# A change to a kernel

A Trainium2 kernel in raw Bass. Each change is traced through the code before it is run; then its result is given, and at the end why.

## The inputs

From the reference program:

~~~python
kernel_name = 'mk_seq_postln_d1_jaxref_r8_ff2d49'
_drawn_inputs = setup_inputs
def setup_inputs(seed: int=0):
    np.random.seed(seed)
    _w = jnp.asarray
    def _L0_attn_setup():
        import jax, jax.numpy as jnp
        import numpy as np
        B, S, D = (2, 256, 256)
        H, G = (16, 4)
        HD = D // H
        KV = HD * G
        key = jax.random.key(seed)
        ks = jax.random.split(key, 5)
        scale = 1.0 / np.sqrt(D)
        return {'x': jax.random.normal(ks[0], (B, S, D), dtype=jnp.float32), 'Wqkv': jax.random.normal(ks[1], (D, D + 2 * KV), dtype=jnp.float32) * scale, 'bqkv': jax.random.normal(ks[2], (D + 2 * KV,), dtype=jnp.float32) * 0.01, 'Wout': jax.random.normal(ks[3], (D, D), dtype=jnp.float32) * scale, 'bout': jax.random.normal(ks[4], (D,), dtype=jnp.float32) * 0.01}
    _L0_attn_in = _L0_attn_setup()
    def _L0_ffn_setup():
        import jax, jax.numpy as jnp
        import numpy as np
        GROUP_SIZE = 64
        def ternary_quant(w_fp32, g=GROUP_SIZE):
            w = w_fp32.astype(jnp.bfloat16)
            w_g = w.reshape(-1, g)
            scale = jnp.clip(jnp.mean(jnp.abs(w_g), axis=-1, keepdims=True), 1e-08, None)
            q = jnp.clip(jnp.round(w_g / scale), -1, 1)
            w_hat = (q * scale).reshape(w.shape)
            return w + jax.lax.stop_gradient(w_hat - w)
        def rms_norm(x):
            eps = jnp.finfo(x.dtype).eps.astype(jnp.float32)
            xf = x.astype(jnp.float32)
            inv = jax.lax.rsqrt(jnp.mean(xf * xf, axis=-1, keepdims=True) + eps)
            return (xf * inv).astype(x.dtype)
        key = jax.random.key(seed)
        k1, k2, k3 = jax.random.split(key, 3)
        B, S, D = (2, 256, 256)
        H = 4 * D
        x = jax.random.normal(k1, (B, S, D), dtype=jnp.float32).astype(jnp.bfloat16)
        w_gate_up = jax.random.normal(k2, (2 * H, D), dtype=jnp.float32) * 0.02
        w_proj = jax.random.normal(k3, (D, H), dtype=jnp.float32) * 0.02
        return {'x': x, 'w_gate_up': w_gate_up, 'w_proj': w_proj}
    _L0_ffn_in = _L0_ffn_setup()
    _d = {'L0_attn_x': _L0_attn_in['x'], 'L0_attn_Wqkv': _L0_attn_in['Wqkv'], 'L0_attn_bqkv': _L0_attn_in['bqkv'], 'L0_attn_Wout': _L0_attn_in['Wout'], 'L0_attn_bout': _L0_attn_in['bout'], 'L0_ffn_w_gate_up': _L0_ffn_in['w_gate_up'], 'L0_ffn_w_proj': _L0_ffn_in['w_proj']}
    _x0 = _d['L0_attn_x']
    _d['L0_attn_x'] = jax.random.normal(jax.random.fold_in(jax.random.key(seed), 1), (16, 256, 256), dtype=_x0.dtype)
    del _x0
    return _d
def setup_inputs(seed=0):
    import zlib
    import numpy as np
    out = dict(_drawn_inputs(seed))
    spreads = {}
    factors = {'L0_attn_bqkv': 5.485, 'L0_attn_bout': 5.462}
    for name, (base, spread) in spreads.items():
        noise = np.random.default_rng([zlib.crc32(name.encode()), seed]).standard_normal(out[name].shape)
        drawn = base * np.exp(spread * noise) if base else spread * noise
        out[name] = jnp.asarray(drawn.astype(out[name].dtype))
    for name, factor in factors.items():
        out[name] = (out[name] * factor).astype(out[name].dtype)
    return out
~~~

## The kernel

This version passes the check below. Parts that the changes do not touch are left out, as marked.

~~~python
from contextlib import ExitStack
import concourse.bass as bass
from concourse import mybir
ALU = mybir.AluOpType
ACT = mybir.ActivationFunctionType
AX = mybir.AxisListType
F32 = mybir.dt.float32
F32R = mybir.dt.float32r
BF16 = mybir.dt.bfloat16
P = 128
B, S, D = 16, 256, 256
H, G, HD = 16, 4, 16
KV = G * HD
F = 4 * D
TT = S // P
DT = D // P
FT = F // P
Q_GROUP = 64
BLOCK = 32
LN_EPS = 1e-5
RMS_EPS = 2.0 ** -23
SLOTS = 8
LOAD_X = 0
X_T = 1
PROJ_Q = 2
PROJ_K = 4
SAVE_Q = 2
STACK_QK = 3
STACK_REST = 8
MAX0 = 9
PROJ_V = 7
SHIFT_T = (13, 17)
EXP0 = 15
PV0 = 16
PV_NORM = (20, 24)
LOAD_RES = 22
ADD_BOUT = 24
PROJ_O = 26
LN1_APPLY = 28
X1_T = 29
FFN0 = 31
DOWN0 = 33
Y_COPY = 40
TWO_BANKS = SLOTS * (B - 1) + EXP0 + SLOTS
SUM_SQ = 40
LN2_STATS = 42
LN2_APPLY = 48
STORE = 50
X_HIGH = 1
Q_COPY = 2
Q_LOW = 2
V_COPY = 7
SHIFT_SPLIT = (13, 17)
O_ADD = 26
# ... lines 55 to 61 left out
MEAN_SQ = 40
INV = 40
RSTD2 = 44
SHORT_ORDER = ("max0", "q", "max1", "sq", "k", "shift0", "o", "shift1", "v", "x", "x1")
SHORT_OFFSET = {"v": PROJ_V, "x": X_T, "q": PROJ_Q, "shift0": SHIFT_T[0], "shift1": SHIFT_T[1],
                "o": PROJ_O, "k": PROJ_K, "x1": X1_T, "sq": SUM_SQ}
SHORT_USES = [(m, name) for m in range(SLOTS) for name in SHORT_ORDER
              if name not in SHORT_OFFSET or SHORT_OFFSET[name] % SLOTS == m]
BANK_TABLE = {0: {"max0": 2, "max1": 1, "sq": 0},
              1: {"max0": 0, "max1": 2, "x": 0, "shift1": 1},
              2: {"max0": 2, "max1": 0, "q": 1, "o": 2},
              3: {"max0": 2, "max1": 1},
              4: {"max0": 0, "max1": 2, "k": 1},
              5: {"max0": 2, "max1": 1, "shift0": 0, "x1": 2},
              6: {"max0": 0, "max1": 1},
              7: {"max0": 0, "max1": 1, "v": 0}}
BANK = {(m, name): BANK_TABLE[m][name] for m, name in SHORT_USES}
W_READ = (1, 2, 3, 5, 8, 10, 12, 14, 16, 18, 20, 22)
W_MAKE = 1
W_TURN = (5, 8, 9, 10, 12, 14, 16, 18, 20, 22, 24, 26)
W_LATER = 9
CLOCK_FROM, CLOCK_TO = 2, 30
W_POOL_FROM = 4
LAST = SLOTS * B + STORE
LATE = SLOTS * (B + 1)
LOOP_FROM, BODY = 64, 2 * SLOTS
LOOPS = (SLOTS * B - LOOP_FROM) // BODY
def first_head(c):
    return 8 * (c // 4) + c % 4
def quadrant(g, i):
    return 2 * (g % 2) + i
class Step:
    def __init__(self, b, s, it):
        self.b, self.s, self.it = b, s, it
        self.par = b % 2
    def count(self, per, extra):
        v = per * self.b + extra
        assert self.it is None or v > 0
        return v if self.it is None else self.it * (2 * per) + v
    def count2(self, per, extra):
        v = per * (self.b // 2) + extra
        assert self.it is None or v > 0
        return v if self.it is None else self.it * per + v
    def seq(self):
        return self.b if self.it is None else self.it * 2 + self.b
class Slot:
    def __init__(self, t, it=None):
        self.t, self.it = t, it
    def once(self, offset):
        if (self.t - offset) % SLOTS:
            return None
        return self.chunk(offset)
    def chunk(self, offset):
        b, s = divmod(self.t - offset, SLOTS)
        if self.it is None and not 0 <= b < B:
            return None
        return Step(b, s, self.it)
def wait(eng, sem, value):
    if isinstance(value, int):
        if value > 0:
            eng.wait_ge(sem, value)
    else:
        eng.wait_ge(sem, value)
def run_slots(eng, slot):
    for t in range(LOOP_FROM):
        slot(Slot(t))
    with eng.Fori(0, LOOPS) as it:
        for t in range(BODY):
            slot(Slot(LOOP_FROM + t, it))
    for t in range(LOOP_FROM + BODY * LOOPS, LAST):
        slot(Slot(t))
def keys(n):
    if n.it is None and n.t == PROJ_Q:
        return Step(0, 0, None)
    st = n.once(PROJ_K)
    return st if st and (st.it is not None or st.b) else None
def late(n):
    return n.it is None and n.t >= LATE
def sums_on_dve(st):
    return st.it is None and st.b == B - 1
def previous_use(slot, position, uses):
    for back in range(slot.t + 1):
        earlier = Slot(slot.t - back, slot.it)
        for use in sorted(uses, key=lambda u: -u[1]):
            st = earlier.once(use[0])
            if st and (back or use[1] < position):
                return st, use
    return None
def postln_layer(nc, x, Wqkv, bqkv, Wout, bout, w_gate_up, w_proj, out):
    ctx = ExitStack()
    with ctx:
        def sb(name, shape, dt=F32):
            return ctx.enter_context(nc.sbuf_tensor(name, shape, dt))
        def ps(name, shape, dt=F32):
            return ctx.enter_context(nc.psum_tensor(name, shape, dt))
        def sem(name):
            return ctx.enter_context(nc.semaphore(name))
        NGU = 2 * F // P
        wgu_raw = sb("wgu_raw", [P, NGU, D])
        wp_raw = sb("wp_raw", [P, DT, F])
        PW = 2 * D
        PG = PW // Q_GROUP
# ... lines 164 to 171 left out
        wpT = sb("wpT", [P, FT, D], F32R)
        wqkv = sb("wqkv", [P, DT, D + 2 * KV])
        wo = sb("wo", [P, DT, D])
        bq = sb("bq", [P, DT])
        bq_s = sb("bq_s", [P, DT])
        bkv = sb("bkv", [2 * KV, 1])
        bo = sb("bo", [P, D])
        ident = sb("ident", [P, P])
        ident_bf = sb("ident_bf", [P, P], BF16)
        ones = sb("ones", [P, 1])
# ... lines 182 to 187 left out
        q_p = sb("q_p", [P, 2, DT, S], F32R)
        kv_f = sb("kv_f", [2 * KV, S])
        k_p = sb("k_p", [KV, 2, S], F32R)
        q_dram = nc.dram_tensor("q_dram", [2, 2, D, S], F32)
        k_dram = nc.dram_tensor("k_dram", [2, 2, KV, S], F32)
        SROWS = 4 * HD
        PAD = SROWS + 1
        XROWS = PAD + 2
        q_st = sb("q_st", [XROWS, 2, H, S], F32R)
        k_st = sb("k_st", [XROWS, 2, G, S], F32R)
        v_ones = sb("v_ones", [P, 2, TT, G, 2 * HD])
        row_max = sb("row_max", [P, 2, H * TT])
        shift_p = [[sb(f"shift{h}_{n}", [H * TT // 2, P], F32R) for n in ("hi", "lo")] for h in range(2)]
        probs = sb("probs", [P, SLOTS, TT, 2, S])
        NB = S // BLOCK
        pvT = sb("pvT", [P, 2 * S])
        den_r = sb("den_r", [P, 2 * NB])
        attB = sb("attB", [P, S])
        attT = sb("attT", [P, DT, S])
        res = sb("res", [P, 2, TT, D])
        r1 = sb("r1", [P, TT, D])
# ... lines 209 to 230 left out
        down_ps = ps("down_ps", [P, TT, D])
        pv_ps = ps("pv_ps", [P, 2, S])
        short_ps = [ps(f"short{i}_ps", [P, TT * S]) for i in range(3)]
        def short(n, name):
            if name == "k" and n.it is None and n.t == PROJ_Q:
                return short_ps[BANK[X_T, "x"]]
            return short_ps[BANK[SHORT_OFFSET.get(name, n.t) % SLOTS, name]]
# ... lines 238 to 240 left out
        q_zeros = [sem(f"q_zeros{i}") for i in range(2)]
        w_act, w_red, w_dve, w_tr, w_ev = sem("w_act"), sem("w_red"), sem("w_dve"), sem("w_tr"), sem("w_ev")
        w_pool = sem("w_pool")
        wo_loaded = sem("wo_loaded")
# ... lines 245 to 248 left out
        q_made, q_read, q_copied, q_lo = sem("q_made"), sem("q_read"), sem("q_copied"), sem("q_lo")
        k_made, k_copied, k_lo = sem("k_made"), sem("k_copied"), sem("k_lo")
        v_made, v_copied = sem("v_made"), sem("v_copied")
        q_saved = [sem(f"q_saved{i}") for i in range(2)]
# ... lines 253 to 260 left out
        pv_done, pv_turned = sem("pv_done"), sem("pv_turned")
        den_done, att_done, att_turned = sem("den_done"), sem("att_done"), sem("att_turned")
        bout_added, o_made = sem("bout_added"), sem("o_made")
        r1_done, bn1_done, var1_done, ve1_done, rstd1_done, x1_done = (
            sem("r1_done"), sem("bn1_done"), sem("var1_done"), sem("ve1_done"), sem("rstd1_done"), sem("x1_done"))
# ... lines 266 to 280 left out
                           wguT[:, :, r * P:(r + 2) * P]))
        for k in range(0, FT, 2):
            pieces.append((wp_raw[:, :, k * P:(k + 2) * P],
                           w_proj.rearrange("(t p) d -> p t d", p=P)[:, :, k * P:(k + 2) * P], [r * 2 * P + a * P for a in range(2) for r in range(DT)],
                           wpT[:, k:k + 2, :]))
        turn_banks = (ffn_ps, down_ps)
        def alternate(n, st):
            return n.it is None and n.t >= TWO_BANKS and st.s % 2 == 1
        def gate_up_bank(n, st, half):
            return exp_ps[:, half, 0:S] if alternate(n, st) else ffn_ps[:, half, :]
        def piece(n, later):
            return W_READ.index(n.t - later) if n.it is None and n.t - later in W_READ else None
        def turned_piece(n, later):
            return W_TURN.index(n.t - later) if n.it is None and n.t - later in W_TURN else None
        def w_dve_count(c):
            return 3 * min(c, W_POOL_FROM) + max(c - W_POOL_FROM, 0)
        def w_pool_count(c):
            return 2 * min(c, W_POOL_FROM) + 4 * max(c - W_POOL_FROM, 0)
        block = ctx.enter_context(nc.Block())
        @block.sync
        def _(sp):
            sp.dma_start(xn[:, 0], x[0].rearrange("(t p) d -> p t d", p=P)).then_inc(x_loaded[0], 16)
            sp.dma_start(xn[:, 1], x[1].rearrange("(t p) d -> p t d", p=P)).then_inc(x_loaded[1], 16)
            for c in range(W_LATER):
                sp.dma_start(pieces[c][0], pieces[c][1]).then_inc(w_loaded[c], 16)
            def sp_wait(semaphore, value):
                wait(sp, semaphore, value)
                if not isinstance(value, int):
                    sp.sem_inc(sp_waited, 1)
            def stack_queries(st, half):
                for c in range(4):
                    sp.dma_start(
                        q_st[c * HD:(c + 1) * HD, st.par, half * H // 2:(half + 1) * H // 2].bitcast(F32),
                        q_dram[st.par, c // 2, half * D // 2:(half + 1) * D // 2].rearrange("(h d) t -> d h t", d=HD)
                    ).then_inc(q_stacked[half][st.par], 16)
            def stack_keys(st):
                sp_wait(k_saved[st.par], st.count2(16, 16))
                for c in range(4):
                    sp.dma_start(
                        k_st[c * HD:(c + 1) * HD, st.par].bitcast(F32),
                        k_dram[st.par, c % 2].rearrange("(g d) t -> d g t", d=HD)).then_inc(k_stacked[st.par], 16)
            def slot(n):
                if st := keys(n):
                    sp_wait(k_lo, st.count(1, 1))
                    sp_wait(k_stacked[st.par], st.count2(64, 0))
                    sp.dma_start(k_dram[st.par].rearrange("a p t -> p a t"), k_p[:].bitcast(F32)
                                 ).then_inc(k_saved[st.par], 16)
                if st := n.once(LOAD_RES):
                    sp_wait(r1_done, st.count(1, -1))
                    sp.dma_start(res[:, st.par], x[st.seq()].rearrange("(t p) d -> p t d", p=P)
                                 ).then_inc(res_loaded[st.par], 16)
                if st := n.once(STACK_QK):
                    sp_wait(q_saved[st.par], st.count2(16, 16))
                    sp_wait(exp_scored, st.count(8, -12))
                    if st.it is None and st.b == 0:
                        stack_keys(st)
                    stack_queries(st, 0)
                    if st.it is None and st.b == 0:
                        stack_queries(st, 1)
                if n.it is None and n.t == STACK_QK + 1:
                    for g in range(G):
                        for i in range(2):
                            at, row = BLOCK * quadrant(g, i) + HD * (g // 2), HD * (g + 4 * i)
                            sp.dma_start(wo[at:at + HD], Wout.rearrange("(h r) n -> r h n", h=2)[row:row + HD]
                                         ).then_inc(wo_loaded, 16)
                    sp.dma_start(bo[:], bout.partition_broadcast(P)).then_inc(wo_loaded, 16)
                    for c in range(W_LATER, len(pieces)):
                        sp.dma_start(pieces[c][0], pieces[c][1]).then_inc(w_loaded[c], 16)
                if st := n.once(SAVE_Q):
                    sp_wait(q_lo, st.count(1, 1))
                    sp_wait(q_stacked[0][st.par], st.count2(64, 0))
                    sp_wait(q_stacked[1][st.par], st.count2(64, 0))
                    sp.dma_start(q_dram[st.par].rearrange("a (m p) t -> p a m t", p=P), q_p[:].bitcast(F32)
                                 ).then_inc(q_saved[st.par], 16)
                if (st := n.once(LOAD_X)) and not (st.it is None and st.b < 2):
                    sp_wait(xT_made, st.count(1, -1))
                    sp.dma_start(xn[:, st.par], x[st.seq()].rearrange("(t p) d -> p t d", p=P)
                                 ).then_inc(x_loaded[st.par], 16)
                if st := n.once(STORE):
                    sp_wait(y_done, st.count(TT, TT))
                    sp.dma_start(out[st.seq()].rearrange("(t p) d -> p t d", p=P), y_out[st.par]
                                 ).then_inc(stored[st.par], 16)
                if (st := n.once(STACK_REST)) and not (st.it is None and st.b == 0):
                    sp_wait(exp_scored, st.count(8, -8))
                    stack_keys(st)
                    stack_queries(st, 1)
                for half in range(2):
                    if st := n.once(SHIFT_T[half]):
                        sp_wait(shift_split, st.count(2, half + 1))
                        for part in range(2):
                            sp.dma_start(
                                q_st[PAD + part:PAD + part + 1, st.par, half * H // 2:(half + 1) * H // 2, :]
                                .bitcast(F32), shift_p[half][part][:].bitcast(F32)).then_inc(shift_loaded[half], 16)
# ... lines 374 to 377 left out
        def _(pe):
            def products(dst, lhs, rhs, start=True, stop=True):
                pairs = list(zip(lhs, rhs))
                for i, (a, b) in enumerate(pairs):
                    last = pe.matmul(dst, a, b, start=start and i == 0, stop=stop and i == len(pairs) - 1)
                return last
            pe.wait_ge(consts_made, 3)
            def turn_weights(c):
                pe.wait_ge(w_pool, w_pool_count(c + 1))
                if c >= 2:
                    pe.wait_ge(w_ev, c - 1)
                flat = w_hat[:, c % 4].rearrange("p g e -> p (g e)")
                for i, at in enumerate(pieces[c][2]):
                    last = pe.transpose(turn_banks[c % 2][:].rearrange("p a b -> p (a b)").bitcast(BF16)[:, i * P:(i + 1) * P],
                                        flat[:, at:at + P], ident_bf[:])
                last.then_inc(w_tr, 1)
            released_by = {"v": (v_copied, 1, 1), "x": (xT_copied, 1, 1), "q": (q_read, 1, 1), "shift0": (shift_split, 2, 1),
                           "shift1": (shift_split, 2, 2),
                           "o": (r1_done, 1, 1), "k": (k_copied, 1, 1), "x1": (x1T_lo, 1, 1),
                           "sq": (ms_done, 1, 1)}
            short_users = [[] for _ in short_ps]
# ... lines 399 to 405 left out
            def use_short(n, name):
                if found := previous_use(n, SHORT_ORDER.index(name), short_users[BANK[n.t % SLOTS, name]]):
                    st, (_, _, released, per, extra) = found
                    wait(pe, released, st.count(per, extra))
                return short(n, name)
            def max_scores(n, st, i):
                if i == 0 and st.s == 0:
                    wait(pe, k_stacked[st.par], st.count2(64, 64))
                if i == 0 and st.s % 4 == 0:
                    wait(pe, q_stacked[st.s // 4][st.par], st.count2(64, 64))
                bank = use_short(n, f"max{i}")
                head = first_head(st.s) + 4 * i
                for t in range(TT):
                    last = pe.matmul(bank[:, t * S:(t + 1) * S], q_st[0:PAD, st.par, head, t * P:(t + 1) * P],
                                     k_st[0:PAD, st.par, st.s % 4, :], start=True, stop=True)
                last.then_inc(max_scored, 1)
            def exp_scores(st):
                wait(pe, shift_loaded[st.s // 4], st.count(32, 32))
                wait(pe, exp_done, st.count(8, st.s))
                for t in range(TT):
                    last = pe.matmul(exp_ps[:, t, :], k_st[:, st.par, st.s % 4, t * P:(t + 1) * P],
                                     q_st[:, st.par, first_head(st.s):first_head(st.s) + 5:4, :], start=True, stop=True)
                last.then_inc(exp_scored, 1)
            def gate_up(n, st):
                wait(pe, x1T_hi, st.count(1, 1))
                if st.it is None and st.b == 0 and st.s == 0:
                    pe.wait_ge(w_ev, len(pieces))
                if alternate(n, st) and n.t - SLOTS < TWO_BANKS and st.s == 1:
                    wait(pe, exp_done, SLOTS * B)
                wait(pe, h_done, st.count(8, st.s - 1 if n.it is None and n.t > TWO_BANKS else st.s))
                for a in range(2):
                    if a:
                        wait(pe, x1T_lo, st.count(1, 1))
                    for half in range(2):
                        c = half * F + st.s * P
                        first = a == 0 and (half == 0 or alternate(n, st))
                        for k in range(DT):
                            last = pe.matmul(gate_up_bank(n, st, half), wguT[:, k, c:c + P], x1T[a][:, st.par, k, :],
                                             start=first and k == 0, stop=a == 1 and k == DT - 1,
                                             skip_group_check=True)
                last.then_inc(ffn_made, 1)
            def down(st):
                wait(pe, h_lo, st.count(8, st.s + 1))
                wait(pe, h_hi, st.count(8, st.s + 1))
                if st.s == 0:
                    wait(pe, y_copied, st.count(1, 0))
                for t in range(TT):
                    for a in range(2):
                        last = pe.matmul(down_ps[:, t, :], h_p[a][:, st.s % 4, t * P:(t + 1) * P], wpT[:, st.s, :],
                                         start=(st.s == 0 and t == 0 and a == 0), stop=(st.s == FT - 1 and a == 1),
                                         skip_group_check=True)
                last.then_inc(down_done, 1)
            def times_v(st):
# ... lines 459 to 470 left out
            def turn(bank, src, done):
                for i, blk in enumerate(src):
                    last = pe.transpose(bank[:, i * P:(i + 1) * P], blk, ident[:])
                last.then_inc(done, 1)
            def turn_maxima(bank, st, half):
                wait(pe, max_taken, st.count(16, 8 * half + 8))
                pe.transpose(bank[0:H * TT // 2, 0:P], row_max[:, st.par, half * H:(half + 1) * H], ident[:]
                             ).then_inc(shift_turned, 1)
            def keep_clock(n, count):
                if n.it is not None or not CLOCK_FROM <= n.t < CLOCK_TO:
                    return
                turned = sum(at < n.t for at in W_TURN)
                if turned:
                    pe.wait_ge(w_ev, turned - 1)
                for _ in range(count):
                    pe.matmul(turn_banks[turned % 2][:, 0, 0:P], ident[:], ident[:], start=True, stop=True)
            def slot(n):
                if st := n.chunk(FFN0):
# ... lines 489 to 510 left out
                if st := n.once(SUM_SQ):
                    bank = use_short(n, "sq")
                    wait(pe, h_summed, st.count(FT - 1, FT - 1))
                    for t in range(TT):
                        last = pe.matmul(bank[:, t:t + 1], sq_sum[:, st.par, t * P:(t + 1) * P], ones[:],
                                         start=True, stop=True)
                    last.then_inc(sq_summed, 1)
                if st := keys(n):
                    bank = use_short(n, "k") if n.t > PROJ_Q else short(n, "k")
                    last = products(bank[:, 0:S], [wqkv[:, k, D:] for k in range(DT)],
# ... lines 521 to 525 left out
                if st := n.once(PROJ_O):
                    bank = use_short(n, "o")
                    wait(pe, att_turned, st.count(2, 2))
                    if st.it is None and st.b == 0:
                        pe.wait_ge(wo_loaded, 16 * (2 * G + 1))
                    for t in range(TT):
                        last = products(bank[:, t * D:(t + 1) * D], [attT[:, m, t * P:(t + 1) * P] for m in range(DT)],
                                        [wo[:, m, :] for m in range(DT)])
                    last.then_inc(o_made, 1)
                if st := n.once(SHIFT_T[1]):
                    bank = use_short(n, "shift1")
                    turn_maxima(bank, st, 1)
                keep_clock(n, 2)
                if st := n.once(PROJ_V):
                    bank = use_short(n, "v")
                    wait(pe, k_copied, st.count(1, 1))
                    turn(bank, [kv_f[:, t * P:(t + 1) * P] for t in range(TT)], v_made)
                keep_clock(n, 2)
                if st := n.chunk(DOWN0):
                    down(st)
                if st := n.once(X_T):
                    bank = use_short(n, "x")
                    wait(pe, x_loaded[st.par], st.count2(16, 16))
                    turn(bank, [xn[:, st.par, t, k * P:(k + 1) * P] for k in range(DT) for t in range(TT)], xT_made)
                if (c := turned_piece(n, 0)) is not None:
                    turn_weights(c)
                if st := n.once(X1_T):
                    bank = use_short(n, "x1")
                    wait(pe, x1_done, st.count(TT, TT))
                    turn(bank, [x1[:, st.par, t, k * P:(k + 1) * P] for k in range(DT) for t in range(TT)], x1_turned)
            run_slots(pe, slot)
        @block.scalar
        def _(act):
            act.dma_start(wqkv[:], Wqkv.rearrange("(t p) n -> p t n", p=P)).then_inc(wqkv_loaded, 16)
            with nc.allow_non_contiguous_dma("bias columns"):
                act.dma_start(bq[:], bqkv[0:D].rearrange("(t p) -> p t", p=P)).then_inc(bias_loaded, 16)
                act.dma_start(bkv[:], bqkv[D:].rearrange("(p o) -> p o", o=1)).then_inc(bias_loaded, 16)
            def read_weights(c):
                raw = pieces[c][0]
                act.wait_ge(w_loaded[c], 16)
                if c >= 2:
                    act.wait_ge(w_pool, w_pool_count(c - 1))
                flat = w_bf[:, c % 2].rearrange("p g e -> p (g e)")
                act.activation(flat.rearrange("p (a b) -> p a b", a=2), raw, ACT.Identity).then_inc(w_act, 1)
                act.wait_ge(w_act, 3 * c + 1)
                act.activation(w_abs[:, c % 2].rearrange("p g e -> p (g e)"), flat, ACT.Abs).then_inc(w_act, 1)
                act.activation(w_sign[:, c % 2].rearrange("p g e -> p (g e)"), flat, ACT.Sign).then_inc(w_act, 1)
            def high(dst, src):
                return act.activation(dst, src, ACT.Identity)
            def both(n, name):
                return short(n, name)[:].rearrange("p (k t) -> p k t", k=2)
            def slot(n):
# ... lines 578 to 582 left out
                if st := n.once(LN2_APPLY):
                    wait(act, shift2_done, st.count(1, 1))
                    wait(act, stored[st.par], st.count2(16, 0))
                    for t in range(TT):
                        act.activation(y_out[st.par][:, t, :], r2[:, t, :], ACT.Identity, bias=shift2[:, t:t + 1],
                                       scale=rstd2[:, t:t + 1]).then_inc(y_done, 1)
                if (c := turned_piece(n, 1)) is not None:
                    act.wait_ge(w_tr, c + 1)
                    high(pieces[c][3], turn_banks[c % 2][:].rearrange("p a b -> p (a b)").bitcast(BF16)[:, 0:4 * P]
                         .rearrange("p (k t) -> p k t", k=2)).then_inc(w_ev, 1)
                if st := n.chunk(EXP0):
                    wait(act, exp_scored, st.count(8, st.s + 1))
# ... lines 595 to 600 left out
                if st := n.once(Q_COPY):
                    if st.it is None and st.b == 0:
                        act.wait_ge(bias_loaded, 16 * 2)
                        act.activation(bq_s[:], bq[:], ACT.Identity, scale=1.0 / HD).then_inc(bq_scaled, 1)
                        act.wait_ge(bq_scaled, 1)
                    wait(act, q_made, st.count(1, 1))
                    wait(act, q_lo, st.count(1, 0))
                    for m in range(DT):
                        last = act.activation(q_f[:, m, :], short(n, "q")[:, m * S:(m + 1) * S], ACT.Identity,
                                              bias=bq_s[:, m:m + 1], scale=1.0 / HD)
                    last.then_inc(q_read, 1)
                    if st.it is not None or st.b > 0:
                        wait(act, q_saved[1 - st.par], Step(st.b - 1, 0, st.it).count2(16, 16))
                    wait(act, q_read, st.count(1, 1))
                    high(q_p[:, 0], q_f[:]).then_inc(q_copied, 1)
                if st := keys(n):
                    wait(act, k_made, st.count(1, 1))
                    wait(act, k_lo, st.count(1, 0))
                    wait(act, v_made, st.count(1, 0))
                    if st.it is not None or st.b > 0:
                        wait(act, k_saved[1 - st.par], Step(st.b - 1, 0, st.it).count2(16, 16))
                    act.activation(kv_f[:], short(n, "k")[:, 0:S], ACT.Identity, bias=bkv[:, 0:1])
                    act.activation(k_p[:, 0, :], short(n, "k")[0:KV, 0:S], ACT.Identity, bias=bkv[0:KV, 0:1]
                                   ).then_inc(k_copied, 1)
                if st := n.chunk(H_HIGH0):
                    wait(act, h_done, st.count(8, st.s + 1))
# ... lines 627 to 634 left out
                    act.activation(dst, h_f[:, st.s % 2, :], ACT.Square).then_inc(h_squared, 1)
                if (c := piece(n, 0)) is not None:
                    read_weights(c)
                if st := n.once(X1_HIGH):
# ... lines 639 to 653 left out
        def _(dve):
            dve.memset(k_st[SROWS:XROWS].bitcast(F32), 1.0).then_inc(k_ones, 1)
            dve.memset(q_st[SROWS:PAD, 0].bitcast(F32), 0.0).then_inc(q_zeros[0], 1)
            def low(dst, src, hi):
                return dve.tensor_tensor(dst, src, hi.bitcast(F32), ALU.subtract)
            def both(n, name):
                return short(n, name)[:].rearrange("p (k t) -> p k t", k=2)
            def take_maximum(n, st, i):
                wait(dve, max_scored, st.count(16, 2 * st.s + i + 1))
                if st.s == 0 and i == 0:
                    wait(dve, shift_turned, st.count(2, -2))
                head = first_head(st.s) + 4 * i
                dve.tensor_reduce(row_max[:, st.par, head * TT:(head + 1) * TT], short(n, f"max{i}")[:].rearrange("p (t k) -> p t k", t=TT), AX.X, ALU.max
                                  ).then_inc(max_taken, 1)
            def shift_rows(n, st, half):
                src = short(n, f"shift{half}")[0:H * TT // 2, 0:P]
                hi, lo = shift_p[half]
                wait(dve, shift_turned, st.count(2, half + 1))
                wait(dve, shift_loaded[half], st.count(32, 0))
                dve.tensor_scalar(hi[:], src, -1.0, None, ALU.mult).then_inc(shift_hi, 1)
                wait(dve, shift_hi, st.count(2, half + 1))
                dve.scalar_tensor_tensor(lo[:], src, -1.0, hi[:].bitcast(F32), ALU.mult, ALU.subtract
                                         ).then_inc(shift_split, 1)
            def x1_low(n, st):
                wait(dve, x1T_hi, st.count(1, 1))
                low(x1T[1][:, st.par], both(n, "x1"), x1T[0][:, st.par]).then_inc(x1T_lo, 1)
            def tern_weights(c):
                dve.wait_ge(w_act, 3 * c + 3)
                dve.tensor_reduce(w_sum[:], w_abs[:, c % 2], AX.X, ALU.add).then_inc(w_red, 1)
                dve.wait_ge(w_red, 3 * c + 1)
                dve.tensor_scalar(w_scale[:, c % 2], w_sum[:], 1.0 / Q_GROUP, 1e-8, ALU.mult, ALU.max).then_inc(w_red, 1)
                dve.wait_ge(w_red, 3 * c + 2)
                dve.tensor_scalar(w_half[:], w_scale[:, c % 2], 0.5, None, ALU.mult).then_inc(w_red, 1)
                dve.wait_ge(w_red, 3 * c + 3)
                if c >= 4:
                    dve.wait_ge(w_tr, c - 3)
                half = w_half[:].unsqueeze(2).broadcast_to([P, PG, Q_GROUP])
                scale = w_scale[:, c % 2].unsqueeze(2).broadcast_to([P, PG, Q_GROUP])
                hat = w_hat[:, c % 4]
                dve.tensor_tensor(hat, w_abs[:, c % 2], half, ALU.is_gt).then_inc(w_dve, 1)
                if c < W_POOL_FROM:
                    dve.wait_ge(w_dve, 3 * c + 1)
                    dve.tensor_tensor(hat, hat, scale, ALU.mult).then_inc(w_dve, 1)
                    dve.wait_ge(w_dve, 3 * c + 2)
                    dve.tensor_tensor(hat, hat, w_sign[:, c % 2], ALU.mult).then_inc(w_dve, 1)
            def slot(n):
                if st := n.chunk(MAX0):
                    take_maximum(n, st, 0)
                if st := n.once(LN2_STATS):
# ... lines 703 to 705 left out
                    for t in range(TT):
                        dve.scalar_tensor_tensor(r2[:, t, :], y_sb[:, t, :], inv[:, t:t + 1], x1[:, st.par, t, :],
                                                 ALU.mult, ALU.add).then_inc(r2_done, 1)
                    for t in range(TT):
                        wait(dve, r2_done, st.count(TT, t + 1))
# ... lines 711 to 717 left out
                if st := n.chunk(GATE0):
                    wait(dve, tanh_done, st.count(8, st.s + 1))
                    dve.scalar_tensor_tensor(gated[:, st.s % 2, :], tanh[:, st.s % 2, :], 1.0, gate_up_bank(n, st, 1),
                                             ALU.add, ALU.mult).then_inc(gated_done, 1)
                if st := n.chunk(H0):
                    wait(dve, gated_done, st.count(8, st.s + 1))
                    wait(dve, h_lo, st.count(8, st.s - 1))
                    wait(dve, h_squared, st.count(8, st.s - 1))
                    dve.tensor_tensor(h_f[:, st.s % 2, :], gated[:, st.s % 2, :], gate_up_bank(n, st, 0), ALU.mult
                                      ).then_inc(h_done, 1)
                if st := n.once(SHIFT_SPLIT[0]):
                    shift_rows(n, st, 0)
                if (st := n.chunk(H_LOW0)) and st.s and sums_on_dve(st):
                    wait(dve, h_squared, st.count(8, st.s + 1))
                    wait(dve, h_summed, st.count(FT - 1, st.s - 1))
                    dve.tensor_tensor(sq_sum[:, st.par, :], sq_sum[:, st.par, :], h_sq[:, st.s % 2, :], ALU.add
                                      ).then_inc(h_summed, 1)
                if (st := n.once(X1_LOW)) and not late(n):
                    x1_low(n, st)
                if st := n.chunk(MAX0):
                    take_maximum(n, st, 1)
                if (c := piece(n, W_MAKE)) is not None:
                    tern_weights(c)
                if st := n.once(SHIFT_SPLIT[1]):
                    shift_rows(n, st, 1)
                if st := n.once(MEAN_SQ):
                    wait(dve, sq_summed, st.count(1, 1))
                    dve.tensor_scalar(ms[:], short(n, "sq")[:, 0:TT], 1.0 / F, 4.0 * RMS_EPS, ALU.mult, ALU.add
                                      ).then_inc(ms_done, 1)
                for half in range(2):
                    if st := n.once(PV_NORM[half]):
                        wait(dve, pv_done, st.count(2, half + 1))
                        wait(dve, att_done, st.count(2, half))
                        dve.transpose(pvT[:], pv_ps[:].rearrange("p g t -> p (g t)")).then_inc(pv_turned, 1)
                        wait(dve, pv_turned, st.count(2, half + 1))
                        dve.reciprocal(den_r[:], pvT[:].rearrange("p (n e) -> p n e", e=BLOCK)[:, :, HD]
                                       ).then_inc(den_done, 1)
                        wait(dve, den_done, st.count(2, half + 1))
                        wait(dve, att_turned, st.count(2, half))
                        dve.tensor_tensor(
                            attB[:].rearrange("p (b g d) -> p g b d", b=NB, g=2),
                            pvT[:].rearrange("p (g b e) -> p g b e", g=2, b=NB)[:, :, :, 0:HD],
                            den_r[:].rearrange("p (g b) -> p g b", g=2).unsqueeze(3).broadcast_to([P, 2, NB, HD]),
                            ALU.mult).then_inc(att_done, 1)
                        wait(dve, att_done, st.count(2, half + 1))
                        wait(dve, o_made, st.count(1, 0))
                        dve.transpose(attT[:, half, :], attB[:]).then_inc(att_turned, 1)
                if st := keys(n):
                    wait(dve, k_copied, st.count(1, 1))
                    low(k_p[:, 1, :], kv_f[0:KV, :], k_p[:, 0, :]).then_inc(k_lo, 1)
                if st := n.once(V_COPY):
                    wait(dve, v_made, st.count(1, 1))
                    wait(dve, pv_done, st.count(2, -2))
                    v = short(n, "v")[:, 0:TT * P].rearrange("p (t r g d) -> p t r g d", t=TT, r=2, g=G)
                    for t in range(TT):
                        last = dve.tensor_copy(v_ones[:, st.par, t, :, 0:HD], v[:, t, 1])
                    last.then_inc(v_copied, 1)
                if st := n.once(O_ADD):
                    wait(dve, o_made, st.count(1, 1))
                    wait(dve, bout_added, st.count(1, 1))
                    wait(dve, x1_done, st.count(TT, 0))
                    dve.tensor_tensor(r1[:], both(n, "o"), res[:, st.par], ALU.add).then_inc(r1_done, 1)
                    wait(dve, r1_done, st.count(1, 1))
                    for t in range(TT):
                        dve.bn_stats(st1[:, t, :], r1[:, t, :]).then_inc(bn1_done, 1)
                    wait(dve, bn1_done, st.count(TT, TT))
# ... lines 784 to 788 left out
        def _(pool):
            pool.memset(ident[:], 0.0).then_inc(consts_made, 1)
            pool.memset(ones[:], 1.0)
            pool.memset(minus_half[:], -0.5)
            pool.memset(minus_one[:], -1.0)
            pool.memset(ln_eps[:], LN_EPS)
            pool.memset(v_ones[:], 1.0)
            pool.wait_ge(consts_made, 1)
            pool.affine_select(out=ident[:], in_=ident[:], compare_op=ALU.not_equal, fill=1.0, base=0,
                               pattern=[[-1, P]], channel_multiplier=1).then_inc(consts_made, 1)
            pool.wait_ge(consts_made, 2)
            pool.tensor_copy(ident_bf[:], ident[:]).then_inc(consts_made, 1)
            pool.wait_ge(consts_made, 3)
            pool.memset(q_st[SROWS:PAD, 1].bitcast(F32), 0.0).then_inc(q_zeros[1], 1)
            pool.wait_ge(q_zeros[1], 1)
            def rsqrt(dst, src, done):
                pool.tensor_tensor(dst, src, minus_half[:], ALU.pow).then_inc(done, 1)
            def slot(n):
                if st := n.chunk(H_LOW0):
                    wait(pool, h_hi, st.count(8, st.s + 1))
                    wait(pool, down_done, st.count(8, st.s - 3))
                    pool.tensor_tensor(h_p[1][:, st.s % 4, :], h_f[:, st.s % 2, :],
                                       h_p[0][:, st.s % 4, :].bitcast(F32), ALU.subtract).then_inc(h_lo, 1)
                    if st.s and not sums_on_dve(st):
                        wait(pool, h_squared, st.count(8, st.s + 1))
                        wait(pool, h_summed, st.count(FT - 1, st.s - 1))
                        pool.tensor_tensor(sq_sum[:, st.par, :], sq_sum[:, st.par, :], h_sq[:, st.s % 2, :], ALU.add
                                           ).then_inc(h_summed, 1)
                if st := n.once(RSTD1):
                    wait(pool, var1_done, st.count(TT, TT))
                    pool.tensor_tensor(ve1[:], mv1[:, :, 1], ln_eps[:], ALU.add).then_inc(ve1_done, 1)
                    wait(pool, ve1_done, st.count(1, 1))
                    rsqrt(rstd1[:], ve1[:], rstd1_done)
                    wait(pool, rstd1_done, st.count(1, 1))
                    pool.tensor_tensor(mean1[:], mv1[:, :, 0], minus_one[:], ALU.mult).then_inc(mean1_done, 1)
                    wait(pool, mean1_done, st.count(1, 1))
                    pool.tensor_tensor(shift1[:], mean1[:], rstd1[:], ALU.mult).then_inc(shift1_done, 1)
                if st := n.once(INV):
                    wait(pool, ms_done, st.count(1, 1))
                    rsqrt(inv[:], ms[:], inv_done)
                if st := n.once(Q_LOW):
                    wait(pool, q_copied, st.count(1, 1))
                    pool.tensor_tensor(q_p[:, 1], q_f[:], q_p[:, 0].bitcast(F32), ALU.subtract).then_inc(q_lo, 1)
                if (c := piece(n, W_MAKE)) is not None:
                    pool.wait_ge(w_dve, w_dve_count(c + 1))
                    hat = w_hat[:, c % 4]
                    if c >= W_POOL_FROM:
                        scale = w_scale[:, c % 2].unsqueeze(2).broadcast_to([P, PG, Q_GROUP])
                        pool.tensor_tensor(hat, hat, scale, ALU.mult).then_inc(w_pool, 1)
                        pool.wait_ge(w_pool, w_pool_count(c) + 1)
                        pool.tensor_tensor(hat, hat, w_sign[:, c % 2], ALU.mult).then_inc(w_pool, 1)
                        pool.wait_ge(w_pool, w_pool_count(c) + 2)
                    pool.tensor_tensor(hat, hat, w_bf[:, c % 2], ALU.subtract).then_inc(w_pool, 1)
                    pool.wait_ge(w_pool, w_pool_count(c + 1) - 1)
                    pool.tensor_tensor(hat, hat, w_bf[:, c % 2], ALU.add).then_inc(w_pool, 1)
                if st := n.once(RSTD2):
                    wait(pool, var2_done, st.count(TT, TT))
                    pool.tensor_tensor(ve2[:], mv2[:, :, 1], ln_eps[:], ALU.add).then_inc(ve2_done, 1)
                    wait(pool, ve2_done, st.count(1, 1))
                    rsqrt(rstd2[:], ve2[:], rstd2_done)
                    wait(pool, rstd2_done, st.count(1, 1))
                    pool.tensor_tensor(mean2[:], mv2[:, :, 0], minus_one[:], ALU.mult).then_inc(mean2_done, 1)
                    wait(pool, mean2_done, st.count(1, 1))
                    pool.tensor_tensor(shift2[:], mean2[:], rstd2[:], ALU.mult).then_inc(shift2_done, 1)
                if st := n.once(ADD_BOUT):
                    if st.it is None and st.b == 0:
                        pool.wait_ge(wo_loaded, 16 * (2 * G + 1))
                    wait(pool, res_loaded[st.par], st.count2(16, 16))
                    for t in range(TT):
                        last = pool.tensor_tensor(res[:, st.par, t, :], res[:, st.par, t, :], bo[:], ALU.add)
                    last.then_inc(bout_added, 1)
            run_slots(pool, slot)
_INS = ["L0_attn_x", "L0_attn_Wqkv", "L0_attn_bqkv", "L0_attn_Wout", "L0_attn_bout", "L0_ffn_w_gate_up",
        "L0_ffn_w_proj"]
def kernel(**inputs):
# ... lines 864 to 869 left out
    for name in _INS:
        a = _np.ascontiguousarray(inputs[name])
        arrays[f"in_{name}_dram"] = a
        args.append(nc.dram_tensor(f"in_{name}_dram", a.shape, _mybir.dt.from_np(a.dtype), kind="ExternalInput").ap())
    out = nc.dram_tensor("out_0_dram", (B, S, D), _mybir.dt.float32, kind="ExternalOutput").ap()
# ... lines 875 to 878 left out
~~~

## The check

Each version is built for the chip and then run in the instruction-level simulator with its race detector on. The run must end, and the outputs must be finite and agree with the reference within bounds. A version can fail by a data race, a semaphore race, a deadlock, NaN or inf, wrong values, a read of memory that it has not written, or a refusal by the build. The simulator fills memory that was never written with NaN and refuses most reads of bytes that still belong to an earlier tile. The race detector takes semaphore waits and drains, with what follows from them, as order. Queue order serves between TensorE's matmuls and transposes, except in the row-tile case below; on another engine it does not order a compute instruction's write after an earlier compute instruction's read, whatever the distance. It also counts as data races, when nothing orders them, two engines on one PSUM bank and 32-partition quadrant, reads included; two matmuls from different row tiles of one tiling mode into one bank and quadrant; and two Pool instructions in which different Q7 cores both read or both write the same 16 partitions, the cores being counted from each operand's start partition. A wait on an engine's compute instruction covers its earlier compute instructions. Most reads of SBUF or PSUM bytes last written under another tensor's name are refused, padding included.

## Change 1, to the kernel above

~~~diff
--- before.py
+++ after.py
@@ -33,6 +33,7 @@
 EXP0 = 15
 PV0 = 16
 PV_NORM = (20, 24)
+PV_BACK = (21, 25)
 LOAD_RES = 22
 ADD_BOUT = 24
 PROJ_O = 26
@@ -81,6 +82,7 @@
 W_TURN = (5, 8, 9, 10, 12, 14, 16, 18, 20, 22, 24, 26)
 W_LATER = 9
 CLOCK_FROM, CLOCK_TO = 2, 30
+CLOCK_WAIT, CLOCK_LONG = 8, 18
 W_POOL_FROM = 4
 LAST = SLOTS * B + STORE
 LATE = SLOTS * (B + 1)
@@ -139,6 +141,10 @@
     return n.it is None and n.t >= LATE
 def sums_on_dve(st):
     return st.it is None and st.b == B - 1
+def product_on_pool(st):
+    return st.it is not None or 2 <= st.b < B - 1
+def low_keys_on_pool(st):
+    return st.it is not None or st.b >= 3
 def previous_use(slot, position, uses):
     for back in range(slot.t + 1):
         earlier = Slot(slot.t - back, slot.it)
@@ -296,6 +302,12 @@
             return 3 * min(c, W_POOL_FROM) + max(c - W_POOL_FROM, 0)
         def w_pool_count(c):
             return 2 * min(c, W_POOL_FROM) + 4 * max(c - W_POOL_FROM, 0)
+        def normalised(eng):
+            return eng.tensor_tensor(
+                attB[:].rearrange("p (b g d) -> p g b d", b=NB, g=2),
+                pvT[:].rearrange("p (g b e) -> p g b e", g=2, b=NB)[:, :, :, 0:HD],
+                den_r[:].rearrange("p (g b) -> p g b", g=2).unsqueeze(3).broadcast_to([P, 2, NB, HD]),
+                ALU.mult).then_inc(att_done, 1)
         block = ctx.enter_context(nc.Block())
         @block.sync
         def _(sp):
@@ -549,6 +561,10 @@
                     turn(bank, [xn[:, st.par, t, k * P:(k + 1) * P] for k in range(DT) for t in range(TT)], xT_made)
                 if (c := turned_piece(n, 0)) is not None:
                     turn_weights(c)
+                if n.it is None and n.t == CLOCK_WAIT:
+                    pe.wait_ge(w_ev, 1)
+                    for _ in range(CLOCK_LONG):
+                        pe.matmul(turn_banks[0][:, 0, 0:P], ident[:], ident[:], start=True, stop=True)
                 if st := n.once(X1_T):
                     bank = use_short(n, "x1")
                     wait(pe, x1_done, st.count(TT, TT))
@@ -677,6 +693,10 @@
             def x1_low(n, st):
                 wait(dve, x1T_hi, st.count(1, 1))
                 low(x1T[1][:, st.par], both(n, "x1"), x1T[0][:, st.par]).then_inc(x1T_lo, 1)
+            def turn_attention(st, half):
+                wait(dve, att_done, st.count(2, half + 1))
+                wait(dve, o_made, st.count(1, 0))
+                dve.transpose(attT[:, half, :], attB[:]).then_inc(att_turned, 1)
             def tern_weights(c):
                 dve.wait_ge(w_act, 3 * c + 3)
                 dve.tensor_reduce(w_sum[:], w_abs[:, c % 2], AX.X, ALU.add).then_inc(w_red, 1)
@@ -752,17 +772,14 @@
                         wait(dve, pv_turned, st.count(2, half + 1))
                         dve.reciprocal(den_r[:], pvT[:].rearrange("p (n e) -> p n e", e=BLOCK)[:, :, HD]
                                        ).then_inc(den_done, 1)
-                        wait(dve, den_done, st.count(2, half + 1))
-                        wait(dve, att_turned, st.count(2, half))
-                        dve.tensor_tensor(
-                            attB[:].rearrange("p (b g d) -> p g b d", b=NB, g=2),
-                            pvT[:].rearrange("p (g b e) -> p g b e", g=2, b=NB)[:, :, :, 0:HD],
-                            den_r[:].rearrange("p (g b) -> p g b", g=2).unsqueeze(3).broadcast_to([P, 2, NB, HD]),
-                            ALU.mult).then_inc(att_done, 1)
-                        wait(dve, att_done, st.count(2, half + 1))
-                        wait(dve, o_made, st.count(1, 0))
-                        dve.transpose(attT[:, half, :], attB[:]).then_inc(att_turned, 1)
-                if st := keys(n):
+                        if not product_on_pool(st):
+                            wait(dve, den_done, st.count(2, half + 1))
+                            wait(dve, att_turned, st.count(2, half))
+                            normalised(dve)
+                            turn_attention(st, half)
+                    if (st := n.once(PV_BACK[half])) and product_on_pool(st):
+                        turn_attention(st, half)
+                if (st := keys(n)) and not low_keys_on_pool(st):
                     wait(dve, k_copied, st.count(1, 1))
                     low(k_p[:, 1, :], kv_f[0:KV, :], k_p[:, 0, :]).then_inc(k_lo, 1)
                 if st := n.once(V_COPY):
@@ -804,6 +821,11 @@
             def rsqrt(dst, src, done):
                 pool.tensor_tensor(dst, src, minus_half[:], ALU.pow).then_inc(done, 1)
             def slot(n):
+                for half in range(2):
+                    if (st := n.once(PV_BACK[half])) and product_on_pool(st):
+                        wait(pool, den_done, st.count(2, half + 1))
+                        wait(pool, att_turned, st.count(2, half))
+                        normalised(pool)
                 if st := n.chunk(H_LOW0):
                     wait(pool, h_hi, st.count(8, st.s + 1))
                     wait(pool, down_done, st.count(8, st.s - 3))
@@ -829,6 +851,10 @@
                 if st := n.once(Q_LOW):
                     wait(pool, q_copied, st.count(1, 1))
                     pool.tensor_tensor(q_p[:, 1], q_f[:], q_p[:, 0].bitcast(F32), ALU.subtract).then_inc(q_lo, 1)
+                if (st := keys(n)) and low_keys_on_pool(st):
+                    wait(pool, k_copied, st.count(1, 1))
+                    pool.tensor_tensor(k_p[:, 1, :], kv_f[0:KV, :], k_p[:, 0, :].bitcast(F32), ALU.subtract
+                                       ).then_inc(k_lo, 1)
                 if (c := piece(n, W_MAKE)) is not None:
                     pool.wait_ge(w_dve, w_dve_count(c + 1))
                     hat = w_hat[:, c % 4]
~~~

### Trace

1. Hunks, in order.
- Constants: `PV_BACK = (21, 25)`, `CLOCK_WAIT, CLOCK_LONG = 8, 18`.
- Predicates: `product_on_pool` (loop, or b 2..14) and `low_keys_on_pool` (loop, or b >= 3).
- `normalised(eng)`: the product attB = pvT * den_r, incrementing `att_done`.
- PE, t = 8: a wait on `w_ev` and 18 matmuls into `turn_banks[0]` (ffn_ps).
- DVE: `turn_attention`, the conditional product, the transpose moved to PV_BACK, and `low` for k_p conditional.
- Pool: the product at the head of the slot, and the low part of k_p after Q_LOW, incrementing `k_lo`.

2. PE clock block. At t = 8, `keep_clock` has turned = 1 (only 5 < 8) and writes bank 1. `turn_weights(1)` then transposes into bank 1. The new `pe.wait_ge(w_ev, 1)` is met by ACT's slot-6 copy of piece 0 out of bank 0.
- Is the bank free for the 18 matmuls? Piece 0 is evacuated once w_ev is 1, and ACT's next read, at t = 9, is of bank 1. Piece 2 is turned into bank 0 at t = 9, behind the dummies on PE. The Trainium skill's PSUM page says matmuls start and complete in program order, and its transposes of 2-byte elements overwrite, so the identity products do not leak into weights.
- Does the wait hang? ACT's slot 6 asks only for `w_tr` >= 1, from PE t = 5. Its earlier read of piece 3 at t = 5 needs `w_pool_count(2)` = 4, from pool slots 2 and 3. Nothing there needs PE past t = 8.
- `ident` is covered by `pe.wait_ge(consts_made, 3)`. Closed.

3. Which batches take which path? Static slots are t < 64, the loop runs 64..127 in four trips of 16, and a tail follows.
- In the loop, PV_NORM half 1 at t = 64 gives b = 5, and half 0 at t = 68 gives b = 6. The loop's last are t = 120 (b = 12, half 1) and t = 124 (b = 13, half 0). PV_BACK in the loop spans b = 5 (t = 65) to b = 13 (t = 125).
- All lie in 2..14, so the loop's constant True agrees with the static test, including b = 12 or 13 pairs that cross the loop end: t = 128 is NORM of b = 13 half 1 and t = 129 its BACK.
- b = 15 is static (t = 140, 144) and stays on DVE.
- Keys in the loop are b = 8..15 (t = 68..124), all >= 3. At t = 132 `chunk` gives b = 16 and returns None. Both engines evaluate the same predicate, so each increment occurs once.

4. Removed DVE waits: `den_done`, `att_turned`, `att_done`, `o_made`. On the pool path the first two are pool's: `wait(pool, den_done, st.count(2, half + 1))` and `wait(pool, att_turned, st.count(2, half))`. The last two moved into `turn_attention`.
- b = 2, half 0: pool at t = 37 waits den_done >= 5 and att_turned >= 4, then makes att_done 5. DVE at t = 37 waits att_done >= 5 and transposes to att_turned 5.
- Half 1: DVE at t = 40 waits att_done >= 5 before rewriting pvT. Pool at t = 41 waits den_done 6 and att_turned 5.
- Can DVE rewrite pvT or den_r while pool reads them? `wait(dve, att_done, st.count(2, half))` precedes the transpose into pvT, and it is met only by the previous product's completion. The reciprocal into den_r stands after that wait. The previous reciprocal's own read of pvT is ordered too, since that product waited on its den_done.
- Can pool rewrite attB before DVE has read it? The att_turned wait closes that for every half. The two handovers also close: b = 1 to 2 by att_turned >= 4, and b = 14 to 15 by `wait(dve, att_done, 30)` and att_turned >= 30.

5. Are att_done and k_lo, now incremented by two engines, subject to a semaphore race? For att_done, DVE's fourth increment precedes its transpose, whose att_turned 4 pool awaits before the fifth. Pool's thirtieth precedes DVE's wait for 30 at b = 15. For k_lo, DVE makes 1..3 (b = 0..2). ACT at b = 3 waits `k_lo` >= 3 before making k_copied 4, and pool waits k_copied >= 4 before its increment. No two increments are unordered.

6. Low keys on pool: `pool.tensor_tensor(k_p[:, 1, :], kv_f[0:KV, :], k_p[:, 0, :].bitcast(F32), ALU.subtract)`.
- Inputs come from ACT's kv_f and k_p[:, 0]. k_copied sits on the later instruction, and a wait on an engine's compute instruction covers its earlier compute instructions.
- Does it overwrite k_p[:, 1] under the earlier save? At b = 3 ACT first waits `k_saved[0]` >= 32, which is b = 2's DMA, and then makes k_copied 4. So the DMA is finished.
- Next, ACT rewrites kv_f only after `k_lo` >= b, which is pool's read. The SP save waits `k_lo`, which follows k_copied, so it sees both parts.
- Operands are SBUF, 64 partitions from 0, with an F32R output as in Q_LOW. All pool operands nearby start at partition 0, so the cores keep their own partitions.

7. Product on pool: operands in SBUF, never PSUM, since pvT is the SBUF copy of pv_ps. The output [P, 2, 8, 16] has strides 16, 32, 1; pvT has 256, 32, 1; den_r has 8, 1, 0. That is three free dims each, the same patterns that DVE's tensor_tensor takes, and 8*2*16 = 256 fills attB. The Trainium skill places elementwise tensor_tensor on GPSIMD and warns only of speed and PSUM, so nothing in it forbids this form.

8. Does the new coupling close a cycle? Pool slot 8b+21 or 8b+25 starts by waiting on DVE's preceding slot.
- That DVE slot waits on PE's pv_done and on earlier att_done, and pool's preceding slot waits on work of its own slot or before in the printed lines. DVE's BACK wait needs only the head of pool's same slot.
- For slots of residue 0, pool's INV waits ms_done, which DVE issues before its PV_NORM[1].
- PROJ_O at 8b+26 waits att_turned 2b+2, from DVE slot 8b+25, one slot earlier. `wait(dve, o_made, st.count(1, 0))` needs the previous batch's PROJ_O at 8b+18.
- For residue 4, pool's low keys wait ACT's k_copied of that slot. ACT's keys block waits PE's k_made, the previous k_lo, v_made and k_saved, none later than this pool instruction. SP's wait on k_lo heads its slot and feeds res_loaded only at 8b+22.
- H_LOW0, RSTD1 and H0 have left-out values; their exact slots are not known, but the new waits reach only work of their own slot or of an earlier one.

9. attT: the transpose moved one slot later still precedes PROJ_O and still waits for o_made of the previous batch before overwriting. The left-out part of times_v may wait on pv_turned, which keeps its engine, count and place.

10. Weighing. No fault is found. The riskiest new access is pool reading pvT and den_r while DVE prepares the next half; `wait(dve, att_done, st.count(2, half))` closes it, with `wait(pool, att_turned, st.count(2, half))` for attB. What remains is the left-out slot offsets and users of these semaphores. The forecast is that the version passes.

Verdict before the run: it passes the check (chance of passing: 87 in 100).

### Result

The version passed the check.

## Why change 1 passed

A near version failed with a data race:

~~~text
PsumBankConflict: PSUM bank conflict (core 0): Activation READ(down_ps) and the earlier PE WRITE(down_ps) both use PSUM bank 3, partitions 0-31, and nothing orders them: the earlier instruction is PE instruction #66 and engine Activation is only synchronized with PE instructions through #48.
Prior Instruction I-602 :  PE Matmult out=[dt.float32@down_ps_set:[[512, 128], [1, 128]]] in=[dt.float32@ident_set:[[128, 128], [1, 128]], dt.float32@ident_set:[[128, 128], [1, 128]]] start_tensor_calc=True stop_tensor_calc=True tile_size=(128, 128) tile_position=(0, 0) 
[cut]
~~~

From that version to this one:

~~~diff
--- before.py
+++ after.py
@@ -563,5 +563,7 @@
                     turn_weights(c)
                 if n.it is None and n.t == CLOCK_WAIT:
-                    keep_clock(n, CLOCK_LONG)
+                    pe.wait_ge(w_ev, 1)
+                    for _ in range(CLOCK_LONG):
+                        pe.matmul(turn_banks[0][:, 0, 0:P], ident[:], ident[:], start=True, stop=True)
                 if st := n.once(X1_T):
                     bank = use_short(n, "x1")
~~~

The easiest place to break was the burst of 18 clock matmuls at t = 8, issued directly after `turn_weights(1)`. That call transposes piece 1 into `turn_banks[1]`, `down_ps`. ACT reads it at t = 9 after `act.wait_ge(w_tr, c + 1)`, that is 2, which the last transpose signals. Any PE write placed behind that transpose in the same bank lies outside this wait.

The near version called `keep_clock(n, CLOCK_LONG)`. At t = 8 its `turned` is 1, since only 5 lies below 8. So it waited for `w_ev` >= 0 and wrote `turn_banks[1]` again. The message fits: ACT is synchronized through PE #48, and the clashing write is #66, 18 instructions later. #48 is likely piece 1's last transpose, and #66 the last clock matmul.

This version names `turn_banks[0]`, `ffn_ps`, and waits `pe.wait_ge(w_ev, 1)`, which ACT raises when it has copied piece 0 out of that bank. ACT next reads `ffn_ps` for piece 2, after `w_tr` >= 3. PE transposes that piece at t = 9, behind the burst, and matmuls complete in program order by the Trainium skill's PSUM page. The rule that two engines may not use one bank and quadrant unordered is in the check, the message and that page.

The trace in hindsight. The forecast was right. Step 2 decided the place that the near version broke: it put the burst in the evacuated bank, closed it with `w_ev` >= 1, and saw that ACT's t = 9 read is of the other bank. No step that carries the verdict proved false, but two side remarks are off. In step 3 no pair of batch 12 crosses the loop end, since its last BACK is t = 121; only batch 13 has one half on each side. Step 7's "warns only of speed and PSUM" passes over the warning that consecutive Pool instructions are no barrier between Q7 cores, which does no harm here because every operand of the new Pool instructions starts at partition 0, and Pool waits on `q_zeros[1]` for its one memset that starts at partition 64. Step 10 ranked pool's reads of pvT and den_r as riskiest; the near run shows that the choice of clock bank was at least as fragile. The pass settles, for the simulator, the doubt in steps 8 and 9 that rested on left-out slot offsets and on `times_v`, and step 7's question whether pool takes the broadcast product. None of this has been run on a chip.

To carry over. When filler matmuls are added on PE, check that their PSUM bank holds no result signalled but not yet read: the reader's wait covers only PE work up to the signalling instruction, not writes issued after it.
